# A change to a kernel

A Trainium2 kernel in raw Bass. Each change is traced through the code before it is run; then its result is given, and at the end why.

## The inputs

From the reference program:

~~~python
kernel_name = 'mk_gnn_resnorm_d1_gnn_r32_455fe7'
~~~

The reference program's inputs, by name, type and shape:

~~~text
x: float32 [3125, 128]
src: int32 [53125]
dst: int32 [53125]
L0_gnn_W1: float32 [128, 256]
L0_gnn_as1: float32 [4, 64]
L0_gnn_ad1: float32 [4, 64]
L0_gnn_b1: float32 [256]
L0_gnn_s1W: float32 [128, 256]
L0_gnn_s1b: float32 [256]
L0_gnn_W2: float32 [256, 256]
L0_gnn_as2: float32 [4, 64]
L0_gnn_ad2: float32 [4, 64]
L0_gnn_b2: float32 [256]
L0_gnn_s2W: float32 [256, 256]
L0_gnn_s2b: float32 [256]
L0_gnn_W3: float32 [256, 768]
L0_gnn_as3: float32 [6, 128]
L0_gnn_ad3: float32 [6, 128]
L0_gnn_b3: float32 [128]
L0_gnn_s3W: float32 [256, 128]
L0_gnn_s3b: float32 [128]
~~~

## The kernel

This version passes the check below. Parts that the changes do not touch are left out, as marked.

~~~python
from contextlib import ExitStack
import numpy as np
import concourse.bass as bass
from concourse import mybir
F32 = mybir.dt.float32
I32 = mybir.dt.int32
ALU = mybir.AluOpType
ACT = mybir.ActivationFunctionType
AX = mybir.AxisListType
P = 128
N = 3125
NB = -(-N // P)
NP = NB * P
E = 53125
TILES = 416
TG = 104
NG4 = TILES // TG
W = 32
GT = P // W
BN = W - 1
CUTS = 544
CG = 68
# ... lines 23 to 29 left out
        self.number, self.D, self.H, self.C, self.CT, self.tiles = number, D, H, C, CT, tiles
        self.ND = D // P
        self.HC = H * C
        self.OUT = self.HC if number < 2 else C
        self.ROW = D + H
# ... lines 35 to 45 left out
def three_layers(tiles):
    layers = []
    for number, (D, H, C, CT) in enumerate(((128, 4, 64, 16), (256, 4, 64, 16), (256, 6, 128, 8))):
        layers.append(Layer(number, D, H, C, CT, tiles, list(layers)))
    return layers
LAYERS = three_layers(TILES)
LAYERS_CUT = three_layers(CUTS)
def wide(ap, axis, shape):
    return ap.unsqueeze(axis).broadcast_to(shape)
def build(nc, x, src, dst, params, out):
    ctx = ExitStack()
    with ctx:
        sems = {}
        def sem(name):
            if name not in sems:
                sems[name] = ctx.enter_context(nc.semaphore(name))
            return sems[name]
        def sb(name, shape, dt=F32):
            return ctx.enter_context(nc.sbuf_tensor(name, shape, dt))
        table = [nc.dram_tensor(f"table{l.number}", (NP, l.ROW), F32, kind="Internal").ap() for l in LAYERS]
        dtable = [nc.dram_tensor(f"dtable{l.number}", (NP, l.H), F32, kind="Internal").ap() for l in LAYERS]
        xT_d = [nc.dram_tensor(f"xT{l.number}_d", (l.D, NP), F32, kind="Internal").ap() for l in LAYERS]
# ... lines 68 to 70 left out
        acc = sb("acc", [P, 12 * NP])
        dm = sb("dm", [6, NP])
        ring = sb("ring", [P, 4224])
        edges = sb("edges", [P, 3 * CUTS])
        idx = edges[:, 0:CUTS].bitcast(I32)
        dloc = edges[:, CUTS:2 * CUTS]
        factE = edges[:, 2 * CUTS:3 * CUTS]
        islot = sb("islot", [P, 2, 16], I32)
# ... lines 79 to 94 stand in the diff
        one_t = carve([P, 2, P])
        sums_operands = carve([P, 2048])
# ... lines 97 to 118 left out
        used[0] = 0
        t1 = carve([P, 768])
        xT = carve([P, 2, 256])
        xo = carve([P, 2, 262])
# ... lines 123 to 128 stand in the diff
        red = carve([P, P])
        stats = carve([P, 6])
        moment = carve([P, 2])
        moments = carve([P, NB, 2])
        scal = carve([P, NB])
        bias = carve([P, 512])
        ps = [ctx.enter_context(nc.psum_tensor(f"ps{i}", [P, 512], F32)) for i in range(8)]
        def g_rows(l):
            t = acc[:, 8 * NP:8 * NP + 2 * l.CT * l.ROW] if l.number == 1 else ring[:, 0:2 * l.CT * l.ROW]
            return t.rearrange("p (s c) -> p s c", c=l.ROW)
        def weighted_of(l, g):
            return sums_operands[:, g % 2 * GT * l.H * W:(g % 2 + 1) * GT * l.H * W]
        def onehots_of(l, par):
            at = 2 * GT * l.H * W + par * l.CT * W
            return sums_operands[:, at:at + l.CT * W]
        def sums(l):
            return acc[:, 0:l.Q * NP].rearrange("p (q n) -> p q n", n=NP)
        wts = ring[:, 0:1792]
        def ab(l, par):
            if l.number == 2 and par == 1:
                return edges[:, 0:1536]
            at = 1792 + par * l.Q * P
            return ring[:, at:at + l.Q * P]
        def prep(k, width=512, dt=F32):
            a = ring[0:TG, k * 512:k * 512 + NG4 * (width // 4)]
            if dt is I32:
                a = a.bitcast(I32)
            return a.rearrange("p (g e) -> p g e", g=NG4)
        srcR, dstR = prep(0, dt=I32), prep(1, dt=I32)
# ... lines 158 to 165 left out
        wofs, aofs, o = [], [], tail
# ... lines 167 to 172 left out
        prod = acc[:, o:o + 768]
        assert o + 768 <= 12 * NP
        def vvec(l):
            o = (0, 12, 36)[l.number]
            return vw[:, o:o + l.ND * 2 * l.H].rearrange("p (d h) -> p d h", h=2 * l.H)
        used[0] = 8 * NP
        def cut_carve(shape, dt=F32):
            size = int(np.prod(shape[1:]))
            a = acc[0:shape[0], used[0]:used[0] + size]
            used[0] += size
            assert used[0] <= 12 * NP, used[0]
            if dt is I32:
                a = a.bitcast(I32)
# ... lines 186 to 199 left out
        boundI = cut_carve([P, 1], I32)
        listI = cut_carve([P, TILES], I32)
        numI = cut_carve([CG, NG8], I32)
        num = cut_carve([CG, NG8])
        fromT = cut_carve([CG, NG8])
        fromI = cut_carve([CG, NG8], I32)
# ... lines 206 to 208 left out
        squares = cut_carve([P, P])
        block = ctx.enter_context(nc.Block())
# ... lines 211 to 217 stand in the diff
            for name in names:
                eng.sem_inc(sem(name), CREDIT[name])
        def give_dma(eng, at, *names):
            for k, name in enumerate(names):
                eng.dma_start(spare[0:1, at + 8 * k:at + 8 * k + 8],
                              src[0:8].unsqueeze(0)).then_inc(sem(name), CREDIT[name])
        def hold(eng, name):
            eng.sem_inc(sem("held_" + name), 1)
        def chunks(eng, l, chunk):
# ... lines 227 to 229 left out
            with eng.Fori(1, half - 1) as i:
# ... lines 231 to 238 left out
        def pipeline(eng, *stages):
            lags = [lag for lag, _ in stages]
            first, end = -(-max(lags) // 2), (NB + min(lags)) // 2
            def peeled(i):
                for lag, stage in stages:
                    if 0 <= i - lag < NB:
                        stage(i - lag, (i - lag) // 2, (i - lag) % 2)
            for i in range(min(lags), 2 * first):
                peeled(i)
            with eng.Fori(first, end) as j:
                for u in range(2):
                    for lag, stage in stages:
                        par = (u - lag) % 2
                        pair = j + (u - lag - par) // 2
                        stage(2 * j + (u - lag), pair, par)
            for i in range(2 * end, NB + max(lags)):
                peeled(i)
# ... lines 256 to 260 left out
        def due(engine, CT, t):
            return [k for k, at in enumerate(STEP_SLOTS[CT][engine]) if at == t]
        def bases(eng, l, c, lag=0):
            _, values = nc.values_load_multi_w_load_instructions(
                baseI[0:1, bass.ds(c * l.CT + DVE_LAG - lag, l.CT)], engines=[eng.engine], min_val=0, max_val=N,
                skip_runtime_bounds_check_because="destinations are node numbers")
            return values
# ... lines 268 to 273 stand in the diff
        def either(eng, layers, cut):
            eng.wait_ge(sem("cut_known"), 1)
            _, (cut_needed,) = nc.values_load_multi_w_load_instructions(
                spare[0:1, 32:33], engines=[eng.engine], min_val=0, max_val=1,
                skip_runtime_bounds_check_because="the flag is 0 or 1")
            with eng.If(cut_needed > 0):
                cut(eng)
                layers(LAYERS_CUT)
            with eng.Else():
                layers(LAYERS)
# ... lines 284 to 292 left out
        def cut_pool(pool):
            pool.wait_ge(sem("vectors"), 10)
# ... lines 295 to 298 left out
            hold(pool, "pool")
            for g in range(NG8):
                pool.indirect_dma_start(out=cutR[:, g, :], out_offset=None, in_=rows_d,
                                        in_offset=bass.IndirectOffsetOnAxis(ap=fromI[:, g:g + 1], axis=0)
# ... lines 303 to 306 left out
        def cut_pe(pe):
# ... lines 308 to 312 left out
            for k, (name, rows) in enumerate((("cut_edges", cutD), ("cut_edges", cutS), ("cut_factor", cutF))):
                pe.wait_ge(sem(name), 1)
                for g in range(NG8):
                    at = ps[2 + k][:, g * CG:(g + 1) * CG] if g < NG8 - 1 else ps[5 + k][:, 0:CG]
                    nc.tensor.transpose(at, rows[:, g, :], ident[0:CG, 0:CG]).then_inc(sem("cut_turned"), 1)
# ... lines 318 to 321 left out
        def cut_v(v):
# ... lines 323 to 355 left out
            v.tensor_tensor(cutS, cutS, cutX, ALU.add).then_inc(sem("cut_edges"), 1)
# ... lines 357 to 360 left out
            link(v.tensor_scalar(cutM[:, :, 1:P], cutL[:, :, 0:P - 1], -BIG, None, ALU.mult))
            link(v.tensor_tensor(cutM[:, :, P + 1:2 * P + 1], cutD, cutD[:, :, 0:1].broadcast_to([CG, NG8, P]), ALU.not_equal))
            v.tensor_scalar(cutM[:, :, P + 1:2 * P + 1], cutM[:, :, P + 1:2 * P + 1], -BIG, None, ALU.mult).then_inc(sem("cut_masks"), 1)
            link(v.tensor_tensor(cutX, cutF, cutN, ALU.mult))
# ... lines 365 to 381 left out
            link(v.tensor_tensor(cut4[:, 3, :], cut4[:, 1, :], cut4[:, 2, :], ALU.add))
            v.tensor_scalar(cut4[:, 2:4, :], cut4[:, 2:4, :], -BIG, None, ALU.mult).then_inc(sem("cut_joins"), 1)
            v.wait_ge(sem("cut_joins"), 1)
            v.sem_inc(sem("cut_ready"), 1)
# ... lines 386 to 391 stand in the diff
                left = E - whole
                sp.dma_start(rows[:, 0:3, :], arr[0:whole].rearrange("(g p e) -> p g e", g=3, p=TG)).then_inc(sem("edges_in"), 16)
# ... lines 394 to 398 left out
            sp.dma_start(nextI[0:TG - 2, 3:4], dst[P * (3 * TG + 1):P * (TILES - 1)].rearrange("(p e) -> p e", e=P)[:, 0:1], allow_slow_non_contiguous=True).then_inc(sem("nexts_in"), 16)
            sp.dma_start(nextI[TG - 2:TG - 1, 3:4], dst[P * (TILES - 1):P * (TILES - 1) + 1].unsqueeze(0), allow_slow_non_contiguous=True).then_inc(sem("nexts_in"), 16)
# ... lines 401 to 410 stand in the diff
            for k, rows in enumerate((srcF, dstF, factR)):
                sp.dma_start(rows_d[:, k * P:(k + 1) * P].rearrange("(g p) e -> p g e", p=TG), rows).then_inc(sem("edges_out"), 16)
# ... lines 413 to 416 left out
            def load_tile_scores(l, c, pair, par):
# ... lines 418 to 421 left out
                hold(sp, "sp")
                sp.wait_ge(sem("expo_ready"), after("expo_ready", n1 - 2))
                hold(sp, "sp")
                for t in range(l.CT):
                    j = t % GT
                    sp.dma_start(bblk[j * W:(j + 1) * W, par, t * l.H:(t + 1) * l.H],
                                 dtable[l.number][bass.ds(first[t], W), :]).then_inc(sem(f"bwin{par}"), 16)
                for h in range(l.H):
                    sp.dma_start(mask[h * l.CT:(h + 1) * l.CT, par, :],
                                 masks_d[bass.ds(c * l.CT, l.CT), :]).then_inc(sem(f"mask{par}"), 16)
                sp.dma_start(joins[0:1, par, 0:l.CT], joins_d[0:1, bass.ds(c * l.CT, l.CT)]).then_inc(sem(f"mask{par}"), 16)
                sp.dma_start(arow[0:1, par, 0:l.H * (l.CT + 1)].rearrange("p (h t) -> p h t", h=l.H)[:, :, 1:l.CT + 1],
                             wide(joins_d[1:2, bass.ds(c * l.CT, l.CT)], 1, [1, l.H, l.CT])).then_inc(sem(f"mask{par}"), 16)
            def load_block(l, k, pair, par):
                sp.wait_ge(sem("skip_done"), after("skip_done", NB * l.number + k + 1 - 2))
                hold(sp, "sp")
                sp.dma_start(xT[:, par, 0:l.D].rearrange("p (d n) -> p d n", n=P),
                             xT_d[l.number].rearrange("(d p) n -> p d n", p=P)[:, :, bass.ds(k * P, P)]).then_inc(sem(f"block_in{par}"), 16)
                if l.number == 2:
                    sp.wait_ge(sem("features"), after("features", NB * 2 + k + 1 - 2))
                    hold(sp, "sp")
# ... lines 443 to 455 stand in the diff
                sp.wait_ge(sem("row_turned"), after("row_turned", k + 1 - 2))
                if last:
                    sp.wait_ge(sem("last_rows_zero"), 1)
                hold(sp, "sp")
                sp.dma_start(xo[0:rows, par, 0:P], x[bass.ds(k * P, rows), :]).then_inc(sem(f"input{par}"), 16)
# ... lines 461 to 474 stand in the diff
                        if more:
                            load_tile_scores(l, *following(c, pair, par))
# ... lines 477 to 479 left out
                    sp.dma_start(wts[:, 0:l.ND * l.HC].rearrange("p (d c) -> p d c", c=l.HC),
                                 p["W"].rearrange("(d p) c -> p d c", p=P)).then_inc(sem("wts_in"), 16)
                    sp.dma_start(wts[:, l.ND * l.HC:l.ND * (l.HC + l.OUT)].rearrange("p (d c) -> p d c", c=l.OUT),
                                 p["sW"].rearrange("(d p) c -> p d c", p=P)).then_inc(sem("wts_in"), 16)
                    for k, name in enumerate(("b", "sb")):
# ... lines 485 to 487 left out
                    if s < 2:
                        pipeline(sp, (-1, load), (2, lambda k, pair, par: store_rows(s + 1, k, pair, par)))
                    else:
                        pipeline(sp, (-1, load))
                        for half, (b0, b1) in enumerate(((0, NB // 2), (NB // 2, NB - 1))):
# ... lines 493 to 496 left out
                        sp.dma_start(out[(NB - 1) * P:N, :], sums(l)[0:N - (NB - 1) * P, 0, (NB - 1) * P:NB * P]).then_inc(sem("out"), 16)
            either(sp, layers, cut_sp)
            sp.wait_ge(sem("out"), 48)
        @block.gpsimd
        def _(pool):
            give_dma(pool, 16, "rows0", "rows1")
# ... lines 503 to 505 left out
                               pattern=[[-1, P]], channel_multiplier=1).then_inc(sem("ident"), 1)
# ... lines 507 to 512 stand in the diff
            pool.wait_ge(sem("edges_out"), 48)
            pool.wait_ge(sem("joins_made"), 1)
            pool.wait_ge(sem("masks_out"), 32)
            def layers(plan):
                for l in plan:
# ... lines 518 to 526 stand in the diff
                        T = l.tile0 + c * l.CT
                        pool.wait_ge(sem(f"rows{par}"), after(f"rows{par}", l.slot0 + 16 * l.CT * pair))
                        hold(pool, "pool")
                        pool.tensor_copy(islot[:, par, 0:l.CT], idx[:, bass.ds(c * l.CT, l.CT)]).then_inc(sem("islot"), 1)
                        pool.wait_ge(sem("islot"), n + 1)
                        for t in range(l.CT):
                            pool.wait_ge(sem("summed"), after("summed", T - 2 * l.CT + t + 1))
                            hold(pool, "pool")
                            pool.indirect_dma_start(
                                out=rows[:, par * l.CT + t, :], out_offset=None, in_=table[s],
                                in_offset=bass.IndirectOffsetOnAxis(ap=islot[:, par, t:t + 1], axis=0)
                            ).then_inc(sem(f"rows{par}"), 16)
                    chunks(pool, l, gather)
# ... lines 540 to 555 stand in the diff
                    HT = l.HT
                    act.wait_ge(sem("bases_made"), 1)
                    def score_step(step, c, pair, par):
                        n = l.chunk0 + c
                        halves = l.GROUPS // 2
                        if step < halves:
# ... lines 562 to 564 left out
                            nc.scalar.activation(one_t, ps[4][:, 0:2 * P].rearrange("p (g e) -> p g e", e=P),
                                                 ACT.Copy).then_inc(sem("turned_copied"), 1)
# ... lines 567 to 575 left out
                    def window(T, t, at, par, n_chunk):
# ... lines 577 to 580 left out
                        act.wait_ge(sem("window"), after("window", 4 * T))
                        nc.scalar.activation(firstcol[0:l.H, t % 2:t % 2 + 1], z[0:l.H, 416:417], ACT.Copy).then_inc(sem("window"), 1)
                        hold(act, "act")
                        nc.scalar.activation(sums(l)[:, :, bass.ds(at + 1, W - 1)],
                                             z[:, 0:l.QW].rearrange("p (q w) -> p q w", w=W)[:, :, 1:W],
                                             ACT.Copy).then_inc(sem("window"), 1)
                        nc.scalar.activation(dm[0:l.H, bass.ds(at + 1, W - 1)], z[0:l.H, 417:417 + W - 1],
                                             ACT.Copy).then_inc(sem("window"), 1)
                        act.wait_ge(sem("window"), after("window", 4 * T + 1))
                        hold(act, "act")
                        nc.scalar.activation(dm[0:l.H, bass.ds(at, 1)], dm[0:l.H, bass.ds(at, 1)], ACT.Identity,
                                             bias=firstcol[0:l.H, t % 2:t % 2 + 1], scale=facT[0:l.H, par, t:t + 1]).then_inc(sem("window"), 1)
# ... lines 593 to 607 left out
                    hold(act, "act")
                    def copy_block(k, pair, par):
                        act.wait_ge(sem("heads_done"), after("heads_done", NB * s + k + 1 - 2))
                        hold(act, "act")
                        nc.scalar.activation(ab(l, par)[:, 0:l.Q * P].rearrange("p (q n) -> p q n", n=P),
                                             sums(l)[:, :, bass.ds(k * P, P)], ACT.Copy).then_inc(sem("sums_copied"), 1)
                    def exponentials(k, pair, par):
                        act.wait_ge(sem("preact"), after("preact", NB * s + k + 1))
                        act.wait_ge(sem("features"), after("features", NB * s + k + 1 - 2))
                        hold(act, "act")
                        nc.scalar.activation(texp[:, par, 0:l.OUT], tsum[:, par, 0:l.OUT], ACT.Exp).then_inc(sem("elu"), 1)
                    if s < 2:
                        pipeline(act, (-1, copy_block), (2, lambda k, pair, par: rows_turned(s + 1, k, pair, par)), (0, exponentials))
                    else:
                        pipeline(act, (-1, copy_block), (0, exponentials))
                        act.wait_ge(sem("variances"), 1)
                        nc.scalar.activation(scal, scal, ACT.Sqrt).then_inc(sem("deviations"), 1)
            either(act, layers, cut_act)
        @block.tensor
        def _(pe):
            give(pe, "turned", "turned_used", "summed", "heads_done", "skip_done", "row_scored", "row_turned")
# ... lines 629 to 632 left out
                    nc.tensor.transpose(ps[k][:, g * TG:(g + 1) * TG], rows[:, g, :], ident[0:TG, 0:TG]).then_inc(sem("edges_turned"), 1)
            pe.wait_ge(sem("ones"), 1)
# ... lines 635 to 641 stand in the diff
                    pe.wait_ge(sem(f"input{par}"), 16 * (pair + 1))
                else:
                    pe.wait_ge(sem("features"), after("features", NB * (s - 1) + k + 1))
                pe.wait_ge(sem("row_copied"), after("row_copied", NB * s + k + 1 - 2))
                hold(pe, "pe")
                for d in range(l.ND):
                    last = nc.tensor.transpose(ps[4 + par][:, d * P:(d + 1) * P], xo[:, par, d * P:(d + 1) * P], ident[:, :])
                last.then_inc(sem("row_turned"), 1)
            def score_rows(s, k, pair, par):
# ... lines 651 to 657 stand in the diff
                last.then_inc(sem("row_scored"), 1)
            pipeline(pe, (0, lambda k, pair, par: turn_rows(0, k, pair, par)), (1, lambda k, pair, par: score_rows(0, k, pair, par)))
            def layers(plan):
                for l in plan:
                    s, H, CT, HT = l.number, l.H, l.CT, l.HT
                    rows = g_rows(l)
                    def turn(c, par, g):
                        pe.wait_ge(sem("turned_copied"), after("turned_copied", pairs_before(l, c, g)))
# ... lines 666 to 669 left out
                    def expand(c, pair, par, g):
                        gg = l.group0 + c * l.GROUPS + g
                        if g % 2 == 0:
                            pe.wait_ge(sem("turned_copied"), after("turned_copied", pairs_before(l, c, g) + 1))
# ... lines 674 to 679 left out
                    def score_step(step, c, pair, par):
# ... lines 681 to 701 left out
                        else:
                            pe.wait_ge(sem("wT"), n + 1)
                            hold(pe, "pe")
# ... lines 705 to 707 left out
                    def chunk(c, pair, par, more):
                        for t in range(CT):
                            T = l.tile0 + c * CT + t
# ... lines 711 to 715 left out
                            pe.wait_ge(sem("window"), after("window", 4 * (T - 3)))
                            pe.wait_ge(sem("merged"), after("merged", T - 3))
                            w = weighted_of(l, g)[:, t % GT * H * W:(t % GT + 1) * H * W]
                            for d in range(l.ND):
                                nc.tensor.matmul(z[:, d * H * W:(d + 1) * H * W], lhsT=rows[:, par * CT + t, d * P:(d + 1) * P],
                                                 rhs=w, start=True, stop=True)
                            nc.tensor.matmul(z[0:H, 416:416 + W], lhsT=wE[:, par, t * H:(t + 1) * H],
                                             rhs=onehots_of(l, par)[:, t * W:(t + 1) * W], start=True, stop=True).then_inc(sem("summed"), 1)
# ... lines 724 to 726 left out
                    chunks(pe, l, chunk)
                    agg_done(pe, l)
# ... lines 729 to 734 stand in the diff
                    last.then_inc(sem("dm_turned"), 1)
                    pe.wait_ge(sem("rden"), 2 * (s + 1))
                    halves = ((0, 0, 3), (2, 3, 6)) if s == 2 else ((0, 0, 4),)
                    def head_products(k, pair, par):
                        eb = NB * s + k
                        pe.wait_ge(sem("sums_copied"), eb + 1)
                        pe.wait_ge(sem("scaled"), after("scaled", eb + 1 - 2))
                        for bank, h0, h1 in halves:
                            for h in range(h0, h1):
                                at = (h - h0) * l.C
                                for d in range(l.ND):
                                    last = nc.tensor.matmul(ps[bank + par][:, at:at + l.C],
                                                            lhsT=ab(l, par)[:, (d * H + h) * P:(d * H + h + 1) * P],
                                                            rhs=Wv[:, d, h * l.C:(h + 1) * l.C], start=d == 0, stop=d == l.ND - 1)
                        last.then_inc(sem("heads_done"), 1)
                    def skip_product(k, pair, par):
                        ins = 2 if s == 2 else 1
                        pe.wait_ge(sem(f"block_in{par}"), 16 * PAIRS[par] * s + 16 * ins * (pair + 1))
                        bank = ps[4 + par] if s == 2 else ps[2 + par]
                        for d in range(l.ND):
                            last = nc.tensor.matmul(bank[:, 0:l.OUT], lhsT=xT[:, par, d * P:(d + 1) * P], rhs=sWv[:, d, :],
                                                    start=d == 0, stop=d == l.ND - 1)
                        last.then_inc(sem("skip_done"), 1)
                    if s < 2:
                        pipeline(pe, (0, head_products), (2, lambda k, pair, par: turn_rows(s + 1, k, pair, par)),
                                 (0, skip_product), (2, lambda k, pair, par: score_rows(s + 1, k, pair, par)))
                    else:
                        pipeline(pe, (0, head_products), (0, skip_product))
            either(pe, layers, cut_pe)
        @block.vector
        def _(v):
            step = [0]
            def link(ins):
                step[0] += 1
                ins.then_inc(sem("prep_step"), 1)
# ... lines 770 to 775 stand in the diff
            link(v.memset(nextI, -1))
            v.sem_inc(sem("nexts_clear"), 1)
# ... lines 778 to 788 left out
            link(v.tensor_tensor(factR, factR, lastR, ALU.mult))
            v.tensor_scalar(factR, factR, 1.0, None, ALU.add).then_inc(sem("factors_made"), 1)
# ... lines 791 to 793 left out
            link(v.tensor_scalar(mt[:, :, P + 1:2 * P + 1], mt[:, :, P + 1:2 * P + 1], -BIG, None, ALU.mult))
            v.wait_ge(sem("last_made"), 1)
            v.tensor_scalar(mt[:, :, 1:P], lastR[:, :, 0:P - 1], -BIG, None, ALU.mult).then_inc(sem("masks_made"), 1)
# ... lines 797 to 802 left out
            v.wait_ge(sem("dstE"), 1)
            link(v.memset(baseI[:, 0:DVE_LAG], 0))
# ... lines 805 to 810 stand in the diff
            v.tensor_scalar(spare[0:1, 32:33], rows4[:, 3, 0:1], float(W), None, ALU.is_ge).then_inc(sem("cut_known"), 1)
            v.wait_ge(sem("cut_known"), 1)
            link(v.memset(rows4[:, 2, 0:1], 1.0))
            link(v.tensor_tensor(rows4[:, 2, 1:TILES], dstE[0:1, 1:TILES], rows4[:, 0, 0:TILES - 1], ALU.not_equal))
# ... lines 815 to 840 stand in the diff
                for l in plan:
                    s, H, CT, HT, C1 = l.number, l.H, l.CT, l.HT, l.CT + 1
                    rows = g_rows(l)
                    half = l.GROUPS // 2
                    steps = half + 5
# ... lines 846 to 852 stand in the diff
                    v.wait_ge(sem("bases_made"), 1)
                    def onehots(c, par, g):
                        v.tensor_tensor(onehots_of(l, par)[:, g * P:(g + 2) * P].rearrange("p (t w) -> p t w", w=W),
                                        wide(iota[:, :], 1, [P, 2 * GT, W]),
                                        wide(dloc[:, bass.ds(c * CT + g * GT, 2 * GT)], 2, [P, 2 * GT, W]),
                                        ALU.is_equal).then_inc(sem("onehots"), 1)
                    def score_step(step, c, pair, par):
# ... lines 860 to 864 left out
                        elif step == half:
                            v.wait_ge(sem("turned_used"), after("turned_used", l.group0 + (c + 1) * l.GROUPS))
                            v.wait_ge(sem(f"rows{par}"), after(f"rows{par}", l.slot0 + 16 * CT * (pair + 1)))
                            v.tensor_tensor(by_head(sc[:, 0:HT]), rows[:, par * CT:(par + 1) * CT, l.D:l.ROW].rearrange("p t h -> p h t"),
                                            ps[5][:, 0:HT].rearrange("p (t h) -> p h t", h=H), ALU.add).then_inc(sem("score_sum"), 1)
                            v.wait_ge(sem("score_sum"), n + 1)
                            v.scalar_tensor_tensor(out=scl[:, 0:HT], in0=sc[:, 0:HT], scalar=SLOPE, in1=sc[:, 0:HT],
                                                   op0=ALU.mult, op1=ALU.max).then_inc(sem("scored"), 1)
                        elif step == half + 1:
                            v.wait_ge(sem("score_turned"), n + 1)
                            v.wait_ge(sem(f"mask{par}"), l.mask0 + 16 * l.MASKS * (pair + 1))
                            v.tensor_tensor_scan(fsc[0:HT, :], mask[0:HT, par, 0:P], ps[6][0:HT, 0:P], 0.0,
                                                 ALU.add, ALU.max).then_inc(sem("forward"), 1)
                            v.wait_ge(sem("forward"), n + 1)
                            v.tensor_tensor_scan(mseg[0:HT, ::-1], mask[0:HT, par, P:0:-1], fsc[0:HT, ::-1], 0.0,
                                                 ALU.add, ALU.max).then_inc(sem("segmax"), 1)
                        elif step == half + 2:
# ... lines 882 to 885 left out
                            v.tensor_tensor_scan(urow[:, 0:H * C1], arow[:, par, 0:H * C1], qrow[:, 0:H * C1], 0.0,
                                                 ALU.add, ALU.max).then_inc(sem("chain"), 1)
                            v.wait_ge(sem("chain"), n + 1)
                            v.tensor_tensor(by_head(vrow[:, 0:HT]), with_carry(urow)[:, :, 0:CT], wide(joins[:, par, 0:CT], 1, [1, H, CT]),
                                            ALU.add).then_inc(sem("incoming"), 1)
# ... lines 891 to 894 left out
                        elif step == half + 3:
                            v.wait_ge(sem("spread"), 2 * (n + 1))
                            v.scalar_tensor_tensor(out=mrun[0:HT, :], in0=mask[0:HT, par, P + 1:2 * P + 1], scalar=ps[7][0:HT, 256:257],
                                                   in1=mseg[0:HT, :], op0=ALU.add, op1=ALU.max).then_inc(sem("run_max"), 1)
# ... lines 899 to 902 left out
                            v.tensor_tensor(by_head(fdg[0:H, 0:HT]), by_head(fac[0:H, par, 0:HT]),
                                            wide(ident[0:H, 0:H], 2, [H, H, CT]), ALU.mult).then_inc(sem("own_factor"), 1)
                            v.wait_ge(sem("own_factor"), n + 1)
                            v.tensor_reduce(facT[0:H, par, 0:CT], fdg[0:H, 0:HT].rearrange("p (h t) -> p t h", h=H),
                                            axis=AX.X, op=ALU.add).then_inc(sem("head_factor"), 1)
                        else:
                            v.wait_ge(sem("weights_turned"), n + 1)
                            v.tensor_tensor(wE[:, par, 0:HT].rearrange("p (t h) -> p t h", h=H),
                                            ps[6][:, 128:128 + HT].rearrange("p (h t) -> p t h", h=H),
                                            wide(factE[:, bass.ds(c * CT, CT)], 2, [P, CT, H]), ALU.mult).then_inc(sem("weights"), 1)
# ... lines 913 to 927 left out
                    def merge(T, t, par, at):
                        z = ps[t % 4]
                        v.wait_ge(sem("window"), after("window", 4 * T + 4))
                        v.wait_ge(sem("merged"), after("merged", T))
                        v.tensor_tensor(tmp[:, t % 2, 0:l.Q].rearrange("p (d h) -> p d h", h=H),
                                        sums(l)[:, :, bass.ds(at, 1)].rearrange("p (d h) o -> p d (h o)", h=H),
                                        wide(fac[:, par, 0:HT].rearrange("p (h t) -> p t h", h=H)[:, t, :], 1, [P, l.ND, H]),
                                        ALU.mult).then_inc(sem("kept"), 1)
                        v.wait_ge(sem("kept"), T + 1)
                        v.tensor_tensor(sums(l)[:, :, bass.ds(at, 1)].rearrange("p q o -> p (q o)"), tmp[:, t % 2, 0:l.Q],
                                        z[:, 0:l.QW].rearrange("p (q w) -> p q w", w=W)[:, :, 0], ALU.add).then_inc(sem("merged"), 1)
# ... lines 939 to 959 left out
                    v.memset(sums(l)[:, :, N:NP], 0.0).then_inc(sem("pads"), 1)
                    v.memset(dm[:, N:NP], 0.0).then_inc(sem("pads"), 1)
                    v.wait_ge(sem("pads"), 2 * (s + 1))
                    v.wait_ge(sem("wts_in"), 64 * (s + 1))
                    v.tensor_tensor(bias[:, 0:l.OUT], bias[:, 0:l.OUT], bias[:, l.OUT:2 * l.OUT], ALU.add).then_inc(sem("bias_made"), 1)
# ... lines 965 to 967 left out
                    v.tensor_scalar(r, ps[7][:, 0:NB * H], 1e-16, None, ALU.add).then_inc(sem("rden"), 1)
# ... lines 969 to 983 left out
                    def combine(k, pair, par):
                        eb = NB * s + k
                        dep = combining(k)
                        v.wait_ge(sem("elu"), after("elu", eb + 1 - 2))
                        v.wait_ge(sem("heads_done"), after("heads_done", eb + 1))
                        hold(v, "dve")
                        t = tsum[:, par, 0:l.OUT]
                        if s < 2:
                            dep(v.tensor_tensor(t1[:, 0:l.HC].rearrange("p (h c) -> p h c", c=l.C),
                                                ps[par][:, 0:l.HC].rearrange("p (h c) -> p h c", c=l.C),
                                                wide(rden[:, bass.ds(k * H, H)], 2, [P, H, l.C]), ALU.mult))
                            v.wait_ge(sem("skip_done"), after("skip_done", eb + 1))
                            v.tensor_tensor(t, t1[:, 0:l.HC], ps[2 + par][:, 0:l.OUT], ALU.add).then_inc(sem("scaled"), 1)
                        else:
                            for half in range(2):
                                last = v.tensor_tensor(t1[:, half * 384:(half + 1) * 384].rearrange("p (h c) -> p h c", c=l.C),
                                                       ps[2 * half + par][:, 0:384].rearrange("p (h c) -> p h c", c=l.C),
                                                       wide(rden[:, bass.ds(k * H + 3 * half, 3)], 2, [P, 3, l.C]), ALU.mult)
                                dep(last)
                            dep(v.tensor_reduce(red[:, :], t1[:, 0:l.HC].rearrange("p (h c) -> p c h", c=l.C), axis=AX.X, op=ALU.add))
                            v.wait_ge(sem("skip_done"), after("skip_done", eb + 1))
                            v.scalar_tensor_tensor(out=t, in0=red[:, :], scalar=1.0 / H, in1=ps[4 + par][:, 0:l.OUT],
                                                   op0=ALU.mult, op1=ALU.add).then_inc(sem("scaled"), 1)
                        v.wait_ge(sem("scaled"), after("scaled", eb + 1))
                        v.tensor_tensor(t, t, bias[:, 0:l.OUT], ALU.add).then_inc(sem("preact"), 1)
                    def activate(k, pair, par):
                        eb = NB * s + k
                        dep = activating(k)
                        v.wait_ge(sem("elu"), after("elu", eb + 1))
# ... lines 1013 to 1019 stand in the diff
                            v.wait_ge(sem(f"block_in{par}"), 16 * PAIRS[par] * s + 32 * (pair + 1))
                            dep(v.tensor_tensor(e, t, e, ALU.max))
                            dep(v.tensor_tensor(red, e, x0[:, par, :], ALU.add))
                            v.tensor_copy(y, red).then_inc(sem("kept_sum"), 1)
                            dep(v.bn_stats(stats, red))
                            hold(v, "dve")
                            dep(v.bn_aggr(moment, stats))
                            hold(v, "dve")
                            v.tensor_copy(moments[:, bass.ds(k, 1), :].rearrange("p a b -> p (a b)"), moment).then_inc(sem("features"), 1)
                    if s < 2:
                        pipeline(v, (0, combine), (1, activate), (2, lambda k, pair, par: scores_out(s + 1, k, pair, par)))
                    else:
                        pipeline(v, (0, combine), (1, activate))
                        v.wait_ge(sem("features"), after("features", 3 * NB))
                        v.wait_ge(sem("kept_sum"), NB)
                        v.tensor_scalar(scal, moments[:, :, 1], EPS, None, ALU.add).then_inc(sem("variances"), 1)
# ... lines 1036 to 1038 left out
                        for k in range(NB):
                            y = sums(l)[:, 0, k * P:(k + 1) * P]
                            last = v.tensor_scalar(y, y, moments[:, k, 0:1], scal[:, k:k + 1], ALU.subtract, ALU.mult)
                            if k in (NB // 2 - 1, NB - 2, NB - 1):
                                last.then_inc(sem("normalized"), 1)
            either(v, layers, cut_v)
def kernel(**inputs):
# ... lines 1046 to 1049 left out
    def put(name):
        a = np.ascontiguousarray(inputs[name])
        arrays["in_" + name] = a
        return nc.dram_tensor("in_" + name, a.shape, mybir.dt.from_np(a.dtype), kind="ExternalInput").ap()
# ... lines 1054 to 1062 left out
~~~

## The check

Each version is built for the chip and then run in the instruction-level simulator with its race detector on. The run must end, and the outputs must be finite and agree with the reference within bounds. A version can fail by a data race, a semaphore race, a deadlock, NaN or inf, wrong values, a read of memory that it has not written, or a refusal by the build. The simulator fills memory that was never written with NaN and refuses most reads of bytes that still belong to an earlier tile.

## Change 1, to the kernel above

~~~diff
--- before.py
+++ after.py
@@ -79,16 +79,16 @@
         baseI = sb("baseI", [1, 2 + CUTS], I32)
         ident = sb("ident", [P, P])
         iota = sb("iota", [P, W])
-        spare = sb("spare", [1, 34], I32)
+        spare = sb("spare", [1, 50], I32)
         ones = sb("ones", [1, P])
         vw = sb("vw", [P, 5 * 12])
-        arena = sb("arena", [P, 4768])
+        arena = sb("arena", [P, 4744])
         used = [0]
         def carve(shape, dt=F32):
             size = int(np.prod(shape[1:]))
             a = arena[0:shape[0], used[0]:used[0] + size]
             used[0] += size
-            assert used[0] <= 4768, used[0]
+            assert used[0] <= 4744, used[0]
             if len(shape) == 3:
                 a = a.rearrange("p (a b) -> p a b", b=shape[2])
             return a
@@ -123,6 +123,7 @@
         bo = carve([P, 2, 6])
         xoT = carve([P, 2, 256])
         tsum = carve([P, 2, 256])
+        all_scores = tsum.rearrange("p a b -> p (a b)")[:, 0:NB * 8].rearrange("p (b c) -> p b c", c=8)
         texp = carve([P, 2, 256])
         rden = carve([P, NB * 6])
         x0 = carve([P, 2, P])
@@ -211,7 +212,7 @@
         CREDIT = {"turned": 8, "turned_used": 8, "turned_copied": 8, "expo_ready": 2, "summed": 32,
                   "window": 16, "merged": 8, "row_out0": 16, "row_out1": 16, "scores_out": 2, "heads_done": 2,
                   "skip_done": 2, "row_scored": 2, "row_turned": 2, "row_copied": 2, "scaled": 2, "preact": 2, "elu": 2,
-                  "features": 2, "rows0": 16, "rows1": 16}
+                  "features": 2, "rows0": 16, "rows1": 16, "xT_out0": 16, "xT_out1": 16, "scores_kept": 2}
         def after(name, count):
             return CREDIT.get(name, 0) + count
         def give(eng, *names):
@@ -268,6 +269,11 @@
         PAIRS = (NB - NB // 2, NB // 2)
         def pairs_before(l, c, g):
             return l.group0 // 2 + c * (l.GROUPS // 2) + g // 2
+        def table0_stored(eng):
+            eng.wait_ge(sem("features_out"), 32)
+            eng.wait_ge(sem("scores_stored"), 32)
+            for par in range(2):
+                eng.wait_ge(sem(f"xT_out{par}"), after(f"xT_out{par}", 16 * PAIRS[par]))
         def agg_done(eng, l):
             eng.wait_ge(sem("window"), after("window", 4 * (l.tile0 + l.tiles)))
             eng.wait_ge(sem("merged"), after("merged", l.tile0 + l.tiles))
@@ -386,6 +392,7 @@
         @block.sync
         def _(sp):
             give_dma(sp, 0, "row_out0", "row_out1")
+            give_dma(sp, 34, "xT_out0", "xT_out1")
             sp.wait_ge(sem("pad_set"), 2)
             for rows, arr in ((srcR, src), (dstR, dst)):
                 whole = 3 * TG * P
@@ -401,10 +408,10 @@
             for l, o, a in zip(LAYERS, wofs, aofs):
                 p = params[l.number]
                 sp.dma_start(acc[:, o:o + l.ND * l.HC].rearrange("p (d c) -> p d c", c=l.HC),
-                             p["W"].rearrange("(d p) c -> p d c", p=P)).then_inc(sem("weights_in"), 16)
+                             p["W"].rearrange("(d p) c -> p d c", p=P)).then_inc(sem("weights_in" if l.number else "weights_in0"), 16)
                 for k, name in enumerate(("as", "ad")):
                     row = p[name].rearrange("h c -> (h c)").unsqueeze(0).broadcast_to([P, l.HC])
-                    sp.dma_start(acc[:, a + k * l.HC:a + (k + 1) * l.HC], row).then_inc(sem("weights_in"), 16)
+                    sp.dma_start(acc[:, a + k * l.HC:a + (k + 1) * l.HC], row).then_inc(sem("weights_in" if l.number else "weights_in0"), 16)
             sp.wait_ge(sem("src_float"), 1)
             sp.wait_ge(sem("dst_float"), 1)
             sp.wait_ge(sem("factors_made"), 1)
@@ -443,13 +450,16 @@
                     sp.dma_start(x0[:, par, :], table[0][bass.ds(k * P, P), 0:P]).then_inc(sem(f"block_in{par}"), 16)
             def store_rows(s, k, pair, par):
                 l = LAYERS[s]
-                sp.wait_ge(sem("scores_out"), after("scores_out", 2 * (NB * s + k + 1)))
+                sp.wait_ge(sem("scores_out"), after("scores_out", 2 * (NB * (s - 1) + k + 1)))
                 hold(sp, "sp")
-                at = 0 if s else l.D
-                sp.dma_start(table[s][bass.ds(k * P, P), at:l.ROW], xo[:, par, at:l.ROW]).then_inc(sem(f"row_out{par}"), 16)
+                sp.dma_start(table[s][bass.ds(k * P, P), :], xo[:, par, 0:l.ROW]).then_inc(sem(f"row_out{par}"), 16)
                 sp.dma_start(dtable[s][bass.ds(k * P, P), :], bo[:, par, 0:l.H]).then_inc(sem(f"row_out{par}"), 16)
                 sp.dma_start(xT_d[s].rearrange("(d p) n -> p d n", p=P)[:, :, bass.ds(k * P, P)],
                              xoT[:, par, 0:l.D].rearrange("p (d n) -> p d n", n=P)).then_inc(sem(f"row_out{par}"), 16)
+            def store_transposed(k, pair, par):
+                sp.wait_ge(sem("row_copied"), after("row_copied", k + 1))
+                hold(sp, "sp")
+                sp.dma_start(xT_d[0][:, bass.ds(k * P, P)], xoT[:, par, 0:P]).then_inc(sem(f"xT_out{par}"), 16)
             def load_input(k, pair, par):
                 last = isinstance(k, int) and k == NB - 1
                 rows = N - (NB - 1) * P if last else P
@@ -461,14 +471,20 @@
             sp.dma_start(table[0][0:N, 0:P], x).then_inc(sem("features_out"), 16)
             sp.wait_ge(sem("pad_rows_zero"), 1)
             sp.dma_start(table[0][N:NP, 0:P], t1[0:NP - N, 0:P]).then_inc(sem("features_out"), 16)
-            pipeline(sp, (-2, load_input), (0, lambda k, pair, par: store_rows(0, k, pair, par)))
+            pipeline(sp, (-2, load_input), (0, store_transposed))
+            sp.wait_ge(sem("scores_kept"), after("scores_kept", NB))
+            H0 = LAYERS[0].H
+            sp.dma_start(table[0][:, P:P + H0].rearrange("(b p) h -> p b h", p=P), all_scores[:, :, 0:H0]).then_inc(sem("scores_stored"), 16)
+            sp.dma_start(dtable[0].rearrange("(b p) h -> p b h", p=P), all_scores[:, :, H0:2 * H0]).then_inc(sem("scores_stored"), 16)
             def layers(plan):
                 for l in plan:
                     s = l.number
                     sp.wait_ge(sem("masks_out"), 32)
                     sp.wait_ge(sem("layer_clear"), 2 * (s + 1))
+                    if s == 0:
+                        table0_stored(sp)
                     for par in range(2):
-                        sp.wait_ge(sem(f"row_out{par}"), after(f"row_out{par}", 48 * PAIRS[par] * (s + 1)))
+                        sp.wait_ge(sem(f"row_out{par}"), after(f"row_out{par}", 48 * PAIRS[par] * s))
                     sp.wait_ge(sem("bases_made"), 1)
                     load_tile_scores(l, 0, 0, 0)
                     def chunk(c, pair, par, more):
@@ -507,6 +523,7 @@
             pool.iota(iotaI, pattern=[[1, W]], base=0, channel_multiplier=0).then_inc(sem("iota"), 1)
             pool.memset(acc[:, 0:4 * NP], 0.0).then_inc(sem("sums_zero"), 1)
             pool.memset(dm[:, :], 0.0).then_inc(sem("sums_zero"), 1)
+            pool.memset(acc[:, 4 * NP:8 * NP], 0.0).then_inc(sem("sums_zero"), 1)
             pool.wait_ge(sem("row_turned"), after("row_turned", NB - 2))
             pool.memset(xo[:, 0, 0:P], 0.0).then_inc(sem("last_rows_zero"), 1)
             pool.wait_ge(sem("idx_made"), 1)
@@ -518,9 +535,9 @@
                     s = l.number
                     rows = g_rows(l)
                     for par in range(2):
-                        pool.wait_ge(sem(f"row_out{par}"), after(f"row_out{par}", 48 * PAIRS[par] * (s + 1)))
+                        pool.wait_ge(sem(f"row_out{par}"), after(f"row_out{par}", 48 * PAIRS[par] * s))
                     if s == 0:
-                        pool.wait_ge(sem("features_out"), 32)
+                        table0_stored(pool)
                     hold(pool, "pool")
                     def gather(c, pair, par, more):
                         n = l.chunk0 + c
@@ -540,16 +557,24 @@
             either(pool, layers, cut_pool)
         @block.scalar
         def _(act):
-            give(act, "turned_copied", "window", "row_copied", "elu")
+            give(act, "turned_copied", "window", "row_copied", "elu", "scores_kept")
             def rows_turned(s, k, pair, par):
                 l = LAYERS[s]
                 tb = NB * s + k
                 act.wait_ge(sem("row_turned"), after("row_turned", tb + 1))
                 act.wait_ge(sem("row_scored"), after("row_scored", tb + 1 - 2))
-                act.wait_ge(sem(f"row_out{par}"), after(f"row_out{par}", 48 * (PAIRS[par] * s + pair)))
+                if s == 0:
+                    act.wait_ge(sem(f"xT_out{par}"), after(f"xT_out{par}", 16 * pair))
+                else:
+                    act.wait_ge(sem(f"row_out{par}"), after(f"row_out{par}", 48 * (PAIRS[par] * (s - 1) + pair)))
                 hold(act, "act")
                 nc.scalar.activation(xoT[:, par, 0:l.D], ps[4 + par][:, 0:l.D], ACT.Copy).then_inc(sem("row_copied"), 1)
-            pipeline(act, (0, lambda k, pair, par: rows_turned(0, k, pair, par)))
+            def keep_scores(k, pair, par):
+                act.wait_ge(sem("row_scored"), after("row_scored", k + 1))
+                hold(act, "act")
+                nc.scalar.activation(all_scores[:, bass.ds(k, 1), :].rearrange("p b c -> p (b c)"), ps[6 + par][:, 0:8],
+                                     ACT.Copy).then_inc(sem("scores_kept"), 1)
+            pipeline(act, (0, lambda k, pair, par: rows_turned(0, k, pair, par)), (1, keep_scores))
             def layers(plan):
                 for l in plan:
                     s = l.number
@@ -635,7 +660,7 @@
             pe.wait_ge(sem("dstE"), 1)
             nc.tensor.matmul(ps[3][:, 0:TILES], lhsT=ones[0:1, :], rhs=dstE[0:1, :], start=True, stop=True).then_inc(sem("firsts"), 1)
             nc.tensor.matmul(ps[6][0:1, 0:TILES], lhsT=ident[:, P - 1:P], rhs=dstE, start=True, stop=True).then_inc(sem("firsts"), 1)
-            pe.wait_ge(sem("vectors"), 10)
+            pe.wait_ge(sem("vectors"), 2)
             def turn_rows(s, k, pair, par):
                 l = LAYERS[s]
                 if s == 0:
@@ -651,7 +676,10 @@
                 l = LAYERS[s]
                 tb = NB * s + k
                 pe.wait_ge(sem("row_copied"), after("row_copied", tb + 1))
-                pe.wait_ge(sem("scores_out"), after("scores_out", 2 * (tb + 1 - 2)))
+                if s == 0:
+                    pe.wait_ge(sem("scores_kept"), after("scores_kept", k + 1 - 2))
+                else:
+                    pe.wait_ge(sem("scores_out"), after("scores_out", 2 * (tb - NB + 1 - 2)))
                 for d in range(l.ND):
                     last = nc.tensor.matmul(ps[6 + par][:, 0:2 * l.H], lhsT=xoT[:, par, d * P:(d + 1) * P], rhs=vvec(l)[:, d, :],
                                             start=d == 0, stop=d == l.ND - 1)
@@ -729,6 +757,7 @@
                     pe.wait_ge(sem("wts_in"), 64 * (s + 1))
                     Wv = wts[:, 0:l.ND * l.HC].rearrange("p (d c) -> p d c", c=l.HC)
                     sWv = wts[:, l.ND * l.HC:l.ND * (l.HC + l.OUT)].rearrange("p (d c) -> p d c", c=l.OUT)
+                    pe.wait_ge(sem("vectors"), 10)
                     pe.wait_ge(sem("pads"), 2 * (s + 1))
                     for k in range(NB):
                         last = nc.tensor.transpose(ps[7][:, k * H:(k + 1) * H], dm[0:H, k * P:(k + 1) * P], ident[0:H, 0:H])
@@ -770,6 +799,17 @@
                 v.wait_ge(sem("prep_step"), step[0])
             give(v, "expo_ready", "merged", "scores_out", "scaled", "preact", "features")
             v.memset(t1[0:NP - N, 0:P], 0.0).then_inc(sem("pad_rows_zero"), 1)
+            def score_vectors(layers):
+                for l in layers:
+                    o, a = wofs[l.number], aofs[l.number]
+                    for k in range(2):
+                        for d in range(l.ND):
+                            v.tensor_tensor(prod[:, 0:l.HC], acc[:, o + d * l.HC:o + (d + 1) * l.HC],
+                                            acc[:, a + k * l.HC:a + (k + 1) * l.HC], ALU.mult).then_inc(sem("vproduct"), 1)
+                            v.wait_ge(sem("vproduct"), (0, 2, 6)[l.number] + k * l.ND + d + 1)
+                            v.tensor_reduce(vvec(l)[:, d, k * l.H:(k + 1) * l.H], prod[:, 0:l.HC].rearrange("p (h c) -> p h c", c=l.C),
+                                            axis=AX.X, op=ALU.add).then_inc(sem("vectors"), 1)
+                            v.wait_ge(sem("vectors"), (0, 2, 6)[l.number] + k * l.ND + d + 1)
             v.memset(srcR[:, 3, :], 0).then_inc(sem("pad_set"), 1)
             v.memset(dstR[:, 3, :], N).then_inc(sem("pad_set"), 1)
             v.memset(ones[:, :], 1.0).then_inc(sem("ones"), 1)
@@ -805,6 +845,8 @@
             v.tensor_copy(baseI[:, DVE_LAG:DVE_LAG + TILES], dstE[0:1, :]).then_inc(sem("bases_made"), 1)
             v.wait_ge(sem("firsts"), 2)
             link(v.tensor_tensor(dloc[:, 0:TILES], dstE, ps[3][:, 0:TILES], ALU.subtract))
+            v.wait_ge(sem("weights_in0"), 48)
+            score_vectors(LAYERS[0:1])
             link(v.tensor_copy(rows4[:, 0, :], ps[6][0:1, 0:TILES]))
             link(v.tensor_tensor(rows4[:, 2, :], rows4[:, 0, :], dstE[0:1, :], ALU.subtract))
             link(v.tensor_reduce(rows4[:, 3, 0:1], rows4[:, 2, :], axis=AX.X, op=ALU.max))
@@ -815,26 +857,16 @@
             link(v.tensor_tensor(rows4[:, 1, :], dstE[0:1, :], rows4[:, 0, :], ALU.not_equal))
             link(v.tensor_tensor(rows4[:, 3, :], rows4[:, 1, :], rows4[:, 2, :], ALU.add))
             v.tensor_scalar(rows4[:, 2:4, :], rows4[:, 2:4, :], -BIG, None, ALU.mult).then_inc(sem("joins_made"), 1)
-            v.wait_ge(sem("weights_in"), 144)
-            for l, o, a in zip(LAYERS, wofs, aofs):
-                for k in range(2):
-                    for d in range(l.ND):
-                        v.tensor_tensor(prod[:, 0:l.HC], acc[:, o + d * l.HC:o + (d + 1) * l.HC],
-                                        acc[:, a + k * l.HC:a + (k + 1) * l.HC], ALU.mult).then_inc(sem("vproduct"), 1)
-                        v.wait_ge(sem("vproduct"), (0, 2, 6)[l.number] + k * l.ND + d + 1)
-                        v.tensor_reduce(vvec(l)[:, d, k * l.H:(k + 1) * l.H], prod[:, 0:l.HC].rearrange("p (h c) -> p h c", c=l.C),
-                                        axis=AX.X, op=ALU.add).then_inc(sem("vectors"), 1)
-                        v.wait_ge(sem("vectors"), (0, 2, 6)[l.number] + k * l.ND + d + 1)
-            v.memset(acc[:, 4 * NP:8 * NP], 0.0).then_inc(sem("sums_zero"), 1)
             def scores_out(s, k, pair, par):
                 l = LAYERS[s]
                 tb = NB * s + k
                 v.wait_ge(sem("row_scored"), after("row_scored", tb + 1))
-                v.wait_ge(sem(f"row_out{par}"), after(f"row_out{par}", 48 * (PAIRS[par] * s + pair)))
+                v.wait_ge(sem(f"row_out{par}"), after(f"row_out{par}", 48 * (PAIRS[par] * (s - 1) + pair)))
                 v.tensor_copy(xo[:, par, l.D:l.ROW], ps[6 + par][:, 0:l.H]).then_inc(sem("scores_out"), 1)
                 v.tensor_copy(bo[:, par, 0:l.H], ps[6 + par][:, l.H:2 * l.H]).then_inc(sem("scores_out"), 1)
-            pipeline(v, (0, lambda k, pair, par: scores_out(0, k, pair, par)))
-            v.wait_ge(sem("row_out0"), after("row_out0", 48 * PAIRS[0]))
+            v.wait_ge(sem("weights_in"), 96)
+            score_vectors(LAYERS[1:])
+            table0_stored(v)
             v.memset(vrow[:, :], 0.0)
             v.memset(urow[:, :], 0.0).then_inc(sem("carry_clear"), 1)
             def layers(plan):
@@ -846,7 +878,7 @@
                     by_head = lambda a: a.rearrange("p (h t) -> p h t", h=H)
                     with_carry = lambda a: a[:, 0:H * C1].rearrange("p (h t) -> p h t", h=H)
                     for par in range(2):
-                        v.wait_ge(sem(f"row_out{par}"), after(f"row_out{par}", 48 * PAIRS[par] * (s + 1)))
+                        v.wait_ge(sem(f"row_out{par}"), after(f"row_out{par}", 48 * PAIRS[par] * s))
                     v.memset(arow, -BIG).then_inc(sem("layer_clear"), 1)
                     v.memset(bblk[:, :, :], 0.0).then_inc(sem("layer_clear"), 1)
                     v.wait_ge(sem("layer_clear"), 2 * (s + 1))
@@ -1013,7 +1045,7 @@
                         e, t = texp[:, par, 0:l.OUT], tsum[:, par, 0:l.OUT]
                         dep(v.tensor_scalar(e, e, 1.0, -1.0, ALU.min, ALU.add))
                         if s < 2:
-                            v.wait_ge(sem(f"row_out{par}"), after(f"row_out{par}", 48 * (PAIRS[par] * (s + 1) + pair)))
+                            v.wait_ge(sem(f"row_out{par}"), after(f"row_out{par}", 48 * (PAIRS[par] * s + pair)))
                             v.tensor_tensor(xo[:, par, 0:l.OUT], t, e, ALU.max).then_inc(sem("features"), 1)
                         else:
                             y = sums(l)[:, 0, bass.ds(k * P, P)]
~~~

### Trace

1. The hunks, in order.
 - `spare` 34→50 words; `arena` 4768→4744 words, with its assert.
 - `all_scores` is a [P,25,8] view of `tsum`.
 - CREDIT gains `xT_out0/1` (16) and `scores_kept` (2).
 - `table0_stored` is new.
 - SP: two credit DMAs at `spare` 34; `weights_in0` split off; `store_rows` re-based to s-1; `store_transposed`; two bulk score stores; layer waits re-based.
 - Pool: third `sums_zero` memset (acc 4NP:8NP) moved here; row_out waits re-based.
 - ACT: `keep_scores` reads ps[6+par]; `rows_turned` waits on `xT_out` for s==0.
 - PE: waits `vectors` 2 early and 10 before the dm transposes; `score_rows` waits on `scores_kept` for s==0.
 - DVE: `score_vectors` split into LAYERS[0:1], then LAYERS[1:]; the layer-0 `scores_out` pipeline removed; waits re-based.

2. Sizes. `give_dma(sp, 34, ...)` writes spare 34:42 and 42:50, inside 50 words. Words 0:16 and 16:32 serve the other credits, and word 32 is the cut flag, so they are disjoint. The second arena layout adds to 768+512+524+12+512+512+512+150+256+128+6+2+50+25+512 = 4481 ≤ 4744. The first layout's lines are left out, so its total cannot be formed. Per partition, spare adds 64 bytes and arena gives back 96.

3. `all_scores` takes arena words 2328..2527 (768+512+524+12+512 precede `tsum`). `NB * 8` = 200 ≤ 512. Writers are `keep_scores` for k=0..24, 8 columns each, which equals 2*H for layer 0. Both stores read [128,25,4] into a [128,25,4] DRAM view with a contiguous last dim, and NP = 25*128 makes the rearrange exact. All 200 columns are written before SP passes `after("scores_kept", NB)` = 27.

4. Does anything reuse those bytes before the stores land? SP, Pool and DVE all call `table0_stored`, which needs `scores_stored` 32. ACT's first chunk writes depend on PE products of DVE's one-hots, and DVE passes `table0_stored` before its layers. `combine` writes `tsum` later on DVE. Ordered on the printed lines.

5. Semaphore values of the layer-0 prologue. PE `scores_kept` wait: 2+k+1-2, so 1 at k=0, 2 at k=1 (both met by the credit), 3 at k=2 (block 0 kept), 25 at k=24. This protects ps[6+par] from being overwritten before ACT reads it. ACT `xT_out{par}`: 16+16*pair; pair 0 needs only the credit, pair 1 needs the first store. The next store on that parity is issued only after `row_copied`, which follows that wait, so two DMAs never race on one count. The final wait is 16+16*13 for parity 0 and 16+16*12 for parity 1; the stores give 13 and 12.

6. Can the prologue deadlock? SP at i: `load_input(i+2)` needs block i turned, then `store_transposed(i)` needs block i copied. PE at i: turn i needs block i-2 copied; score i-1 needs block i-1 copied and block i-3 kept. ACT at i: copy i needs block i turned, i-2 scored and i-2 stored; keep i-1 needs i-1 scored. Trips 0, 1, 12, 24 and 25 each use only earlier events. Block 24's input also needs `last_rows_zero`; Pool gives it after 23 turns, and its new memset precedes that wait with no wait of its own. No cycle.

7. Re-based counts. Layer-1 `store_rows` at k=0 waits scores_out 2+2*1 = 4, the credit plus two copies. `score_rows` at s=1, k=0 waits 0 and at k=2 waits 4. `activate` at s=0 waits row_out 16+48*pair; three DMAs of 16 per block give 48. At layer s the start wait is 16+48*PAIRS*s, which for s=1 is all of layer 1's stores. Consistent.

8. ps[6] is the sharpest question. PE writes it with the `firsts` matmul, and DVE reads it in `link(v.tensor_copy(rows4[:, 0, :], ps[6][0:1, 0:TILES]))`. That read now comes after the increments that take `vectors` to 2, so PE's `vectors` wait no longer covers it. The Trainium skill's PSUM page states that a TensorE write with a VectorE read on one bank and quadrant is a collision. Could block 0's score matmul start first?
 - It needs `row_copied`, hence `row_turned`, hence `input0`, a DMA that SP issues in its pipeline.
 - Before that, SP must have stored `joins_d`: `load_tile_scores` reads it, and the only relevant printed wait in SP's layer head is `masks_out` 32.
 - The printed Pool and ACT prologues hold no such store, so it falls in SP's left-out lines just after the `edges_out` stores. It can only be correct after `joins_made`, which follows the ps[6] read in DVE's linked chain.
 So SP's stream places the read before `input0`. That rests on inference, since the lines are left out.

9. Vectors. L0 needs 3 DMAs = 48 on `weights_in0`; L1 and L2 need 6 = 96 on `weights_in`. The product counts run 1,2, then 3..6, then 7..10. PE reads vw 0:8 while DVE later writes from column 12: disjoint. PE waits for 10 before any layer-1 score. `prod` is re-written only after a `vectors` wait.

10. The moved memset of acc 4NP:8NP: could it clobber live data? It now runs early on Pool. `tail`, the start of the weights, is left out. The assert against 12*NP, and `cut_pool` waiting for `vectors` 10 before using space carved from 8NP, fit weights lying above 8NP. The `sums_zero` total stays 3, now from one engine. No printed line waits for it.

11. Removed ordering. SP formerly reached its layers only after `scores_out`, thus after all vectors. Without the cut, SP's layer loads touch none of the weight space. The cut path of SP is left out; `cut_pool` keeps its own wait. `table[0]` features, scores and `xT_d[0]` are all covered by `table0_stored` on both SP and Pool before any load.

12. Weighing. Counts, aliasing and ordering close on the printed lines. The riskiest new access is block 0's score matmul into ps[6] against DVE's late read; SP's joins store before its input pipeline orders it, by inference. The early memset of acc is second. No certain fault stands, so the forecast is that the version passes.

Verdict before the run: it passes the check (chance of passing: 80 in 100).

### Result

The version passed the check.

## Why change 1 passed

A near version deadlocked:

~~~text
DeadlockException: Deadlock detected!
simulate(): machine quiescent with 10 timeline(s) still parked — deadlock:
  Core 0: PE waits for ACT, ACT waits for PE.
  The program has branches, so an instruction said to be still to come may never run.
  Core 0: PE is stuck at I-22231 (Matmult, kernel.py:684): scores_kept (Sem125) is 0 and must be >= 1. ACT I-8055 (Activation, kernel.py:575) would add 1, but comes 1 instruction after I-8054, where ACT is stuck; 4 more instructions would add to it.
[cut]
~~~

From that version to this one:

~~~diff
--- before.py
+++ after.py
@@ -558,5 +558,5 @@
         @block.scalar
         def _(act):
-            give(act, "turned_copied", "window", "row_copied", "elu")
+            give(act, "turned_copied", "window", "row_copied", "elu", "scores_kept")
             def rows_turned(s, k, pair, par):
                 l = LAYERS[s]
~~~

The place that the near version breaks is the first score of block 0. In `score_rows`, PE waits `after("scores_kept", k + 1 - 2)`. `after` adds `CREDIT["scores_kept"]`, which is 2, so the thresholds are 1 at k=0 and 2 at k=1. Kept blocks alone cannot meet either of them, because `keep_scores(k)` first waits through `row_scored` for PE's score of block k. Only ACT's opening `give(act, ..., "scores_kept")`, which increments by 2, breaks that circle.

The near version lacks only that name. Its message matches: PE is parked with `scores_kept` at 0, needing 1, and ACT's I-8055, which would add 1, comes one instruction after I-8054, where ACT is stuck. The part of the message shown does not name ACT's semaphore. It is likely `row_scored` at 2+1 = 3, since `rows_turned(1)` needs only the credit there.

With the credit, blocks 0 and 1 start free, k=2 needs 3 and k=24 needs 25. SP's final wait for 27 equals 2 plus 25 kept blocks.

The deciding rule comes from the code: a name in `CREDIT` raises every `after` threshold, so some engine must really give that amount. The message shows the circle that forms otherwise. The passing run is the simulator's; a chip run is not run.

The trace in hindsight. The forecast was right. Step 5 decided it: its values 1, 2, 3 and 25, and "both met by the credit", are waits that rest on the credit, and the near version stops at the first of them. It took the credit as given, and neither it nor step 6 quoted the `give` line that supplies it. 

Step 8 rested on left-out lines and an inference about where SP stores the joins. The pass with the race detector settles that the simulator found no race on ps[6], but not which line orders it. Step 10 guessed where the weights lie in `acc`; the correct values in this run settle that the early memset harms nothing there. The first arena layout in step 2 was printed only in part, and the build accepted it.

To carry over. When a semaphore is added to a table of starting credits that raises its wait thresholds, find the instruction that gives exactly that credit before the first wait, and check that no wait at or below the credit depends on the waiter's own later work.
